# A change to a kernel

A Trainium2 kernel in raw Bass. Each change is traced through the code before it is run; then its result is given, and at the end why.

## The inputs

From the reference program:

~~~python
kernel_name = 'mk_flamingo_gated_d1_seqx_r2_16b317'
~~~

The reference program's inputs, by name, type and shape:

~~~text
x: float32 [16, 256, 1024]
ctx_1024: float32 [16, 256, 512]
mask_Bx1x2048_ff1: float32 [16, 1, 1024]
mask_Bx1x1024_ff1: float32 [16, 1, 512]
g_xattn: float32 [1]
g_ffn: float32 [1]
L0_xattn_wq: float32 [256, 256]
L0_xattn_bq: float32 [256]
L0_xattn_wk: float32 [256, 256]
L0_xattn_bk: float32 [256]
L0_xattn_wv: float32 [256, 256]
L0_xattn_bv: float32 [256]
L0_xattn_wo: float32 [256, 256]
L0_xattn_bo: float32 [256]
L0_xattn_gamma: float32 [256]
L0_xattn_beta: float32 [256]
L0_ffn_w1: float32 [1024, 1024]
L0_ffn_w3: float32 [1024, 1024]
L0_ffn_w2: float32 [1024, 1024]
L0_ffn_wr: float32 [8, 1024]
~~~

## The kernel

This version passes the check below. Parts that the changes do not touch are left out, as marked.

~~~python
from contextlib import ExitStack
import concourse.bass as bass
from concourse import mybir
ALU = mybir.AluOpType
ACT = mybir.ActivationFunctionType
AX = mybir.AxisListType
F32 = mybir.dt.float32
F16 = mybir.dt.float16
BF16 = mybir.dt.bfloat16
I32 = mybir.dt.int32
U32 = mybir.dt.uint32
RMAX = bass.bass_isa.ReduceOp.max
P = 128
NB = 16
S = 256
T = 1024
TC = 512
HD = 32
NE = 8
CH = S // P
TT = T // P
CT = TC // P
PAIRS = NB // 2
TOK = 2 * S
FT = T // P
KT = TOK // P
GROUPS = FT + 2 * KT
STAGES = 15
EPS = 1e-5
SCORE = 1.0 / float(S // 8 ** 0.5)
XS = 1024.0
WS = 1024.0
TS = 64.0
MS = 8.0
SMALL = 16 * 15
W1_TR = range(3, 7)
ROUTER_FIRST = (7, 8, 9)
ROUTER = (6, 7, 8)
H1S = 2.0 ** -16
H2S = 2.0 ** -16
def build(nc, a, out):
    ctx = ExitStack()
    def sb(name, shape, dt=F32):
        return ctx.enter_context(nc.sbuf_tensor(name, shape, dt))
    def sem(name):
        return ctx.enter_context(nc.semaphore(name))
    def need(eng, s, count):
        if isinstance(count, int) and count <= 0:
            return
        eng.wait_ge(s, count)
# ... lines 51 to 54 left out
    def first_pair(j):
        return isinstance(j, int) and j == 0
    def token_stages(j):
        return (12, 14) if first_pair(j) else (13, 14)
    with ctx:
# ... lines 60 to 68 left out
        h1_lo = sb("h1_lo", [P, FT, TOK], F16)
# ... lines 70 to 85 left out
        bv_b = act_t[:, 1, S:2 * S].rearrange("p (c n) -> p c n", c=CH)
# ... lines 87 to 96 left out
        wqk_hi = sb("wqk_hi", [P, CH, 2 * S], F16)
        wqk_lo = sb("wqk_lo", [P, CH, 2 * S], F16)
# ... lines 99 to 101 left out
        bv_hi = sb("bv_hi", [P, CH, P], F16)
        bv_lo = sb("bv_lo", [P, CH, P], F16)
        wr_t = sb("wr_t", [P, FT, 2 * NE], F16)
        acc = sb("acc", [P, FT, 2 * NE])
        ident = sb("ident", [P, P])
# ... lines 107 to 118 left out
        mvc = sb("mvc", [P, 8, 2])
        co = sb("co", [P, 4, 2])
        co2 = sb("co2", [P, 4, 2])
        coc = sb("coc", [P, 5, 8])
# ... lines 123 to 125 left out
        tg = sb("tg", [P, 2])
        wsum = sb("wsum", [P, 2, FT])
        sc = sb("sc", [P, 4, 4])
        ms = sb("ms", [P, 2, 4])
# ... lines 130 to 142 left out
        gts = sb("gts", [P, KT, 2 * NE], F16)
        acs = qkb_b[:, 0:FT * NE].rearrange("p (f n) -> p f n", f=FT)
        wrs = x_hi[0:NE, 0].rearrange("p c t -> p (c t)").bitcast(F32)
        out8 = x_lo[0:NE, 0].rearrange("p c t -> p (c t)").bitcast(F32)
        bank = [ctx.enter_context(nc.psum_tensor(f"bank{n}", [P, 512], F32)) for n in range(8)]
        att = bank[0:4]
        fbk = bank[4:6]
        rbk, abk = bank[6], bank[7]
        wbk = bank[4:8]
        x_in = [sem(f"x_in{b}") for b in range(2)]
        out_done = [sem(f"out_done{b}") for b in range(2)]
        y_in = [sem(f"y_in{b}") for b in range(2)]
        names = """mrow_in w1a_in w1b_in w3a_in w3b_in small_in
            ident_set s_zero sc_zero w_rows w_max w_all w_clamp w_bits w_scale w_tr w_hi w_lo wr_tr wr_hi wr_lo
            ws_stat ws_mv ws_var ws_rstd ws_coef ws_norm ws_tr ws_copy ws_lo
            mask_tr mask_copy mask_sq tg_set gcol_set bias_set fs_part fs_set
# ... lines 159 to 168 left out
        sm = {n: sem(n) for n in names}
# ... lines 170 to 172 left out
        wn = ub[:, 0, :].rearrange("p (w n) -> p w n", w=8)
        ws = ub[:, 1, :].rearrange("p (w n) -> p w n", w=8)
        msk = act_t[:, 0, 0:P]
        mskc = act_t[0:NB * CT, 0, P:2 * P]
        vrow = act_t[0:6, 0, 2 * P:3 * P]
        vcol = act_t[:, 1, 0:6]
        graw = act_t[:, 1, 8:10]
        smalls = [(wn[:, 2 * n:2 * n + 2, :], a[w].rearrange("(c p) n -> p c n", p=P))
                  for n, w in enumerate(("wq", "wk", "wv", "wo"))]
        smalls += [(wrs, a["wr"]), (msk, a["mask"].rearrange("q o (t p) -> (q o t) p", p=P)),
                   (mskc, a["mask_cond"].rearrange("q o (t p) -> (q o t) p", p=P)),
                   (qkb_b[:, 0:S], a["bq"].partition_broadcast(P)), (qkb_b[:, S:2 * S], a["bk"].partition_broadcast(P)),
                   (bo_b[:, :], a["bo"].partition_broadcast(P)),
# ... lines 186 to 193 left out
        def _(sp):
            def load_x(j):
                for b in range(2):
                    need(sp, out_done[b], 16 * j)
                    need(sp, sm["xs2_ready"], 2 * j + b - 1)
                    sp.dma_start(xa[b], xd[2 * j + b]).then_inc(x_in[b], 16)
            def load_y(j, b):
                need(sp, sm["e_mm"], TT * (2 * j + b - 1))
                sp.dma_start(ya[b], yd[2 * j + b]).then_inc(y_in[b], 16)
            def load_mask(q):
                need(sp, sm["xpre_ready"], q)
                sp.dma_start(mrow[:, :], a["mask"][q, 0, :].partition_broadcast(P)).then_inc(sm["mrow_in"], 16)
            def store(j):
                for b in range(2):
                    q = 2 * j + b
                    need(sp, sm["x2_ready"], 4 * q + 4)
                    sp.dma_start(od[q], xa[b]).then_inc(out_done[b], 16)
            def pair(j, last=False):
                load_x(j)
                load_mask(2 * j + 1)
                if not last:
                    load_y(j + 1, 0)
                    load_mask(2 * j + 2)
                    load_y(j + 1, 1)
                store(j)
            load_x(0)
            for dst, src in smalls[8:]:
                sp.dma_start(dst, src).then_inc(sm["small_in"], 16)
            for b in range(2):
                sp.dma_start(ya[b], yd[b]).then_inc(y_in[b], 16)
            load_mask(0)
            sp.wait_ge(sm["small_in"], SMALL)
            for w, dst in (("w1", w1n), ("w3", w3n)):
                for k in range(FT):
# ... lines 228 to 246 left out
        def _(pool):
# ... lines 248 to 260 left out
            def coefs(q, mvt, cot, n, eps, scale, what, used, mask=None):
                s_mv, s_var, s_rstd, s_coef = (sm[what + x] for x in ("_mv", "_var", "_rstd", "_coef"))
                pool.wait_ge(s_mv, q + 1)
                if used is not None:
                    need(pool, *used)
                pool.tensor_tensor(cot[:, 1, 0:n], mvt[:, 0:n, 0], minus[:, 0:n], ALU.mult)
                pool.tensor_scalar(cot[:, 0, 0:n], mvt[:, 0:n, 1], eps, scale ** -2, ALU.add, ALU.mult)\
                    .then_inc(s_var, 1)
                pool.wait_ge(s_var, q + 1)
                if mask is None:
                    pool.tensor_tensor(cot[:, 2, 0:n], cot[:, 0, 0:n], nhalf[:, 0:n], ALU.pow).then_inc(s_rstd, 1)
                else:
                    pool.tensor_tensor(cot[:, 4, 0:n], cot[:, 0, 0:n], nhalf[:, 0:n], ALU.pow)\
                        .then_inc(sm["cn_mask"], 1)
                    pool.wait_ge(sm["cn_mask"], q + 1)
                    pool.tensor_tensor(cot[:, 2, 0:n], cot[:, 4, 0:n], mask, ALU.mult).then_inc(s_rstd, 1)
                pool.wait_ge(s_rstd, q + 1)
                pool.tensor_tensor(cot[:, 3, 0:n], cot[:, 1, 0:n], cot[:, 2, 0:n], ALU.mult).then_inc(s_coef, 1)
            def largest(n, k):
                pool.wait_ge(sm["w_max"], n + 1)
                pool.partition_all_reduce(sc[:, k, 1:2], sc[:, k, 0:1], P, RMAX).then_inc(sm["w_all"], 1)
            def y_largest(j, n):
                pool.wait_ge(sm["y_max"], 2 * j + 2)
                pool.tensor_tensor(pspare[:, :], minus[:, 0:1], minus[:, 0:1], ALU.mult)
                pool.partition_all_reduce(ms[:, 1, 0:n], ms[:, 0, 0:n], P, RMAX).then_inc(sm["y_all"], 1)
            def ln1(q):
                coefs(q, mv, co, CH, EPS, XS, "ln1", (sm["xs_ready"], q))
            def x_low(q, b):
                pool.wait_ge(sm["xhi_ready"], q + 1)
                pool.tensor_tensor(x_lo[:, b], xs[b], x_hi[:, b], ALU.subtract).then_inc(sm["xlo_ready"], 1)
            def add_beta(q, b, c):
                for n in (2 * c, 2 * c + 1):
                    h = slice(TC * (n % 2), TC * (n % 2) + TC)
                    if n == 0:
                        pool.wait_ge(sm["mrow_in"], 16 * (q + 1))
                        pool.wait_ge(sm["xs_ready"], q + 1)
                        pool.wait_ge(sm["gcol_set"], 1)
                        need(pool, sm["xpre_ready"], q)
# ... lines 299 to 303 left out
                    pool.tensor_tensor(xa[b][:, c, h], xa[b][:, c, h], mtmp[:, :], ALU.add)\
                        .then_inc(sm["mtmp_step" if n < 3 else "xpre_ready"], 1)
            def attention(j, s, jn=None):
                if s == 1 and first_pair(j):
                    largest(1, 0)
                if s == 12 and jn is not None:
                    y_largest(jn, 2)
                if s in (3, 4) and not first_pair(j):
                    ln1(2 * j + s - 3)
                if s in (2, 3):
                    b = s - 2
                    pool.wait_ge(sm["sm_copy"], 2 * j + b + 1)
                    pool.tensor_tensor(u[b], bo_b[:, :].unsqueeze(1).broadcast_to([P, TT, S]),
                                       m1c[:, b, :].unsqueeze(2).broadcast_to([P, TT, S]), ALU.mult)\
                        .then_inc(sm["ub_part"], 1)
                if s in (5, 6):
                    x_low(2 * j + s - 5, s - 5)
                if s in (1, 2) and first_pair(j):
                    add_beta(s - 1, s - 1, 0)
                    add_beta(s - 1, s - 1, 1)
                if s in (7, 8):
                    b, q = s - 7, 2 * j + s - 7
                    if s == 7 and not first_pair(j):
                        add_beta(q, b, 0)
                    coefs(q, mvc, coc, TT, EPS * XS * XS, 1.0, "cn", (sm["v_ready"], TT * q), m1c[:, b, :])
                    if s == 8 and not first_pair(j):
                        add_beta(q, b, 0)
                    if not first_pair(j):
                        add_beta(q, b, 1)
                if s in (10, 11):
                    b, q = s - 10, 2 * j + s - 10
                    coefs(q, mv2, co2, CH, EPS, XS, "ln2", (sm["xs2_ready"], q))
            ln1(0)
            ln1(1)
            coefs(0, mvc, coc, 8, EPS, 1.0, "ws", None)
            pool.wait_ge(sm["w_max"], 1)
            y_largest(0, 4)
            for s in range(STAGES):
                attention(0, s, 1)
            largest(2, 1)
            with pool.Fori(0, PAIRS - 2) as i:
                for s in range(STAGES):
                    attention(i + 1, s, i + 2)
# ... lines 347 to 349 left out
        def _(pe):
            def prepare():
                pe.wait_ge(sm["ident_set"], 1)
                pe.wait_ge(sm["small_in"], SMALL)
                pe.transpose(fbk[0][:, 0:P], msk, ident[:, :])
                pe.transpose(fbk[0][:, P:P + NB * CT], mskc, ident[0:NB * CT, 0:NB * CT])
                pe.transpose(fbk[0][:, 2 * P:2 * P + 6], vrow, ident[0:6, 0:6]).then_inc(sm["mask_tr"], 1)
                for d in range(FT):
                    last = pe.transpose(fbk[1][:, NE * d:NE * d + NE], wrs[:, P * d:P * d + P], ident[0:NE, 0:NE])
                last.then_inc(sm["wr_tr"], 1)
                pe.wait_ge(sm["ws_norm"], 8)
                for n in range(3):
                    for r in range(4):
                        w, o, c = (r // 2, r % 2, n) if n < 2 else (3, r % 2, r // 2)
                        last = pe.transpose(att[n][:, P * r:P * r + P], ws[:, 2 * w + o, P * c:P * c + P], ident[:, :])
                    last.then_inc(sm["ws_tr"], 1)
                pe.wait_ge(sm["ws_copy"], 3)
                pe.wait_ge(sm["ws_lo"], 2)
                pe.wait_ge(sm["wv_lo_set"], 1)
                pe.wait_ge(sm["bv_lo_set"], 1)
            def weight(i):
                src, n = (w1n, w3n)[i // 16], i % 16
                if i == 0:
                    pe.wait_ge(sm["mask_copy"], 1)
                    pe.wait_ge(sm["wr_lo"], 1)
                if n == 0:
                    for half in "ab":
                        pe.wait_ge(sm[f"w{1 + 2 * (i // 16)}{half}_in"], 64)
                need(pe, sm["w_lo"], i - 3 if i < 16 else i - 1)
                bk = wbk[i % 4] if i < 16 else wbk[2 + i % 2]
                for r in range(4):
                    last = pe.transpose(bk[:, P * r:P * r + P], src[:, n // 2, 4 * (n % 2) + r, :], ident[:, :])
                last.then_inc(sm["w_tr"], 1)
            def project(q, b, t):
                if t == 0:
# ... lines 385 to 408 left out
                    mm = pe.matmul(att[3][:, S * g:S * g + S], sblk[:, b, g, :], wo_t[:, g, :], start=True, stop=True)
                mm.then_inc(sm["t1_mm"], 1)
            def times_value(q, b):
                pe.wait_ge(sm["t1_evac"], q + 1)
                need(pe, *((sm["sm_copy"], q + 2) if b == 0 else (sm["mt_lo"], q)))
                parts = ((wv_hi, t1_hi), (wv_hi, t1_lo), (wv_lo, t1_hi))
                for c in range(CH):
# ... lines 416 to 464 left out
            def attention(j, s, d):
                b = s % 2
                if s == 0 and d in (4, 5, 6, 7):
                    project(2 * j, 0, (4, 5, 6, 7).index(d))
                elif s == 2 and d in (3, 4, 6, 7):
                    project(2 * j + 1, 1, (3, 4, 6, 7).index(d))
                elif s in (1, 3) and d == 2:
                    scores(2 * j + s // 2, s // 2)
                elif s in (3, 4) and d == 4:
                    out_times_scores(2 * j + s - 3, s - 3)
                elif (s, d) in ((4, 0), (5, 2)):
                    times_value(2 * j + s - 4, s - 4)
                elif s in (7, 8):
                    b = s - 7
                    long_product(2 * j + b, b, d)
                elif s in (10, 11) and d % 2 == 0:
                    attention_back(2 * j + b, b, d // 2)
                elif s in token_stages(j) and d % 2 == 0:
                    b = token_stages(j).index(s)
                    tokens_transposed(2 * j + b, b, d // 2)
# ... lines 485 to 561 left out
            for s in range(STAGES):
                if s in W1_TR:
                    for i in range(4):
                        weight(4 * (s - W1_TR[0]) + i)
                for d in range(FT):
                    attention(0, s, d)
            pe.wait_ge(sm["w_lo"], 16)
# ... lines 569 to 587 left out
        def _(act):
            def normed(q, b, c_, s_coef, s_done):
                act.wait_ge(s_coef, q + 1)
                for c in range(CH):
                    ins = act.activation(xs[b][:, c, :], xa[b][:, c, :], ACT.Identity,
                                         bias=c_[:, 3, c:c + 1], scale=c_[:, 2, c:c + 1])
                ins.then_inc(s_done, 1)
            for dst, src in smalls[:8]:
                act.dma_start(dst, src).then_inc(sm["small_in"], 16)
            for b in range(2):
                normed(b, b, co, sm["ln1_coef"], sm["xs_ready"])
            act.wait_ge(sm["small_in"], SMALL)
            act.activation(tg[:, :], graw, ACT.Tanh).then_inc(sm["tg_set"], 1)
            act.wait_ge(sm["ws_coef"], 1)
            for n in range(8):
                act.activation(ws[:, n, :], wn[:, n, :], ACT.Identity, bias=coc[:, 3, n:n + 1], scale=coc[:, 2, n:n + 1])\
                    .then_inc(sm["ws_norm"], 1)
            for n in range(3):
                act.wait_ge(sm["ws_tr"], n + 1)
                if n < 2:
                    act.activation(wqk_hi[:, n, :], att[n][:, :], ACT.Copy, scale=WS).then_inc(sm["ws_copy"], 1)
                else:
                    act.activation(wo_t[:, :, :], att[n][:, :].rearrange("p (c n) -> p c n", c=CH), ACT.Copy)\
                        .then_inc(sm["ws_copy"], 1)
            act.wait_ge(sm["ws_norm"], 8)
            act.activation(wv_hi[:, :, :], ws[:, 4:6, :], ACT.Copy, scale=WS).then_inc(sm["wv_hi_set"], 1)
            act.wait_ge(sm["w_scale"], 1)
            act.wait_ge(sm["bias_set"], 1)
            act.activation(bv_hi[:, :, :], bv_b[:, :, :], ACT.Copy, scale=sc[:, 3, 2:3]).then_inc(sm["bv_hi_set"], 1)
            act.wait_ge(sm["wr_tr"], 1)
            act.activation(wr_t[:, :, 0:NE], fbk[1][:, 0:FT * NE].rearrange("p (d n) -> p d n", d=FT), ACT.Copy,
                           scale=sc[:, 2, 2:3]).then_inc(sm["wr_hi"], 1)
            def weight(i):
                dst, n, k = (w1_hi, w3_hi)[i // 16], i % 16, i // 16
                if n == 0:
                    act.wait_ge(sm["w_scale"], 2 + k)
                act.wait_ge(sm["w_tr"], 2 * (i // 2) + 2)
                bk = wbk[i % 4] if i < 16 else wbk[2 + i % 2]
                act.activation(dst[:, n // 2, 512 * (n % 2):512 * (n % 2) + 512], bk[:, :], ACT.Copy,
                               scale=sc[:, k, 2:3]).then_inc(sm["w_hi"], 1)
            def y_high(j, b):
                act.wait_ge(sm["y_scale"], j + 1)
                act.activation(y_hi[b], ya[b], ACT.Copy, scale=ysc[:, 1, b:b + 1]).then_inc(sm["y_hi_set"], 1)
            def attention(j, s):
                if s in (0, 2):
                    b, q = s // 2, 2 * j + s // 2
                    for t in range(CT):
                        act.wait_ge(sm["qk_evac"], CT * q + t + 1)
                        act.activation(qk[b][:, t, 0:S], qk[b][:, t, 0:S], ACT.Copy, scale=mcc[:, b, t:t + 1])\
                            .then_inc(sm["q_ready"], 1)
                if s in (1, 3):
                    q = 2 * j + s // 2
                    act.wait_ge(sm["sm_sub"], q + 1)
                    act.activation(dg[:, :, :], dg[:, :, :], ACT.Exp, scale=SCORE).then_inc(sm["sm_exp"], 1)
                if s in (4, 5):
                    b, q = s - 4, 2 * j + s - 4
                    act.wait_ge(sm["mt_mm"], q + 1)
                    act.activation(m_hi[:, b], att[2][:, :].rearrange("p (c n) -> p c n", c=CH), ACT.Copy,
                                   scale=MS / (WS * TS))\
                        .then_inc(sm["mt_hi"], 1)
                    act.wait_ge(sm["cb_mm"], q + 1)
                    act.activation(cb[:, b, :], att[3][:, 0:S], ACT.Copy, scale=fs[:, 4:5]).then_inc(sm["cb_evac"], 1)
                if s in (3, 4):
                    q = 2 * j + s - 3
                    act.wait_ge(sm["t1_mm"], q + 1)
                    act.activation(t1_hi[:, :, :], att[3][:, :].rearrange("p (c n) -> p c n", c=CH), ACT.Copy,
                                   scale=TS).then_inc(sm["t1_high"], 1)
                if s in (8, 9):
                    b, q = s - 8, 2 * j + s - 8
                    act.wait_ge(sm["cn_coef"], q + 1)
                    for t in range(TT):
                        act.activation(u[b][:, t, :], u[b][:, t, :], ACT.Identity, bias=coc[:, 3, t:t + 1],
                                       scale=coc[:, 2, t:t + 1]).then_inc(sm["v_ready"], 1)
                if s in token_stages(j):
                    b = token_stages(j).index(s)
                    q = 2 * j + b
                    for n in range(4):
                        act.wait_ge(sm["g_mm"], 4 * q + n + 1)
                        act.activation(xt_hi[:, 2 * n:2 * n + 2, S * b:S * b + S],
                                       att[n][:, :].rearrange("p (t n) -> p t n", t=2), ACT.Copy)\
                            .then_inc(sm["xt_hi_set"], 1)
                if s in (11, 12):
                    normed(2 * j + s - 11, s - 11, co2, sm["ln2_coef"], sm["xs2_ready"])
            def attention_late(j, s, jn=None):
                if s in (13, 14) and jn is not None:
                    y_high(jn, s - 13)
                if s in (4, 5) and not first_pair(j):
                    normed(2 * j + s - 4, s - 4, co, sm["ln1_coef"], sm["xs_ready"])
# ... lines 676 to 685 left out
            def gates(j):
                act.wait_ge(sm["rt_gap"], j + 1)
                act.activation(gd[:, 1, :], gd[:, 0, :], ACT.Exp, scale=fs[:, 2:3]).then_inc(sm["rt_exp"], 1)
# ... lines 689 to 701 left out
                    attention_late(ja, g - 1, jn)
                if g == (ROUTER_FIRST if w3 else ROUTER)[1]:
                    gates(j)
            def row_sums(k):
                for half in "ab":
                    act.wait_ge(sm[f"w{1 + 2 * k}{half}_in"], 64)
                for f in range(FT):
                    spoil = ((xt_hi, xt_lo), (h1_hi, h1_lo))[k][f // 4][:, 2 * (f % 4):2 * (f % 4) + 2, :]
                    spoil = spoil.rearrange("p a n -> p (a n)").rearrange("p (k c) -> p k c", k=FT)
                    act.activation(spoil.bitcast(BF16), (w1n, w3n)[k][:, :, f, :], ACT.Abs,
                                   accum_out=wsum[:, k, f:f + 1]).then_inc(sm["w_rows"], 1)
            for b in range(2):
                y_high(0, b)
            row_sums(0)
            for s in range(STAGES):
                if s in W1_TR:
                    for i in range(4):
                        weight(4 * (s - W1_TR[0]) + i)
                attention(0, s)
                attention_late(0, s, 1)
                if s in (4, 6):
                    b = (s - 4) // 2
                    act.wait_ge(sm["qk_mm"], CT * (b + 1))
                    act.activation(x_hi[:, b], xs[b], ACT.Copy).then_inc(sm["xhi_ready"], 1)
                if s == 6:
                    row_sums(1)
            act.wait_ge(sm["fs_set"], 1)
            for g in range(GROUPS):
                group(0, g, 1, w3=True, jn=2)
# ... lines 731 to 743 left out
        def _(dve):
            def carry():
                dve.memset(spare[:, :], 0.0)
            def y_largest(j, b):
                dve.wait_ge(y_in[b], 16 * (j + 1))
                dve.tensor_reduce(ms[:, 0, b:b + 1], ya[b], AX.XY, ALU.max, apply_absolute_value=True)\
                    .then_inc(sm["y_max"], 1)
            def y_scale(j):
                dve.wait_ge(sm["y_all"], j + 1)
                dve.tensor_scalar(ysc[:, 0, :], ms[:, 1, 0:2], 1e-30, None, ALU.max).then_inc(sm["y_clamp"], 1)
                dve.wait_ge(sm["y_clamp"], j + 1)
                si = ysc[:, :, :].bitcast(I32)
                dve.tensor_scalar(si[:, 0, :], si[:, 0, :], 0x7F800000, None, ALU.bitwise_and)\
                    .then_inc(sm["y_bits"], 1)
                dve.wait_ge(sm["y_bits"], j + 1)
                dve.tensor_scalar(si[:, 1, :], si[:, 0, :], -1.0, float(268 << 23), ALU.mult, ALU.add)
                dve.tensor_scalar(si[:, 2, :], si[:, 0, :], -float(24 << 23), None, ALU.add).then_inc(sm["y_scale"], 1)
            def y_low(j, b):
                dve.wait_ge(sm["y_hi_set"], 2 * j + b + 1)
                dve.scalar_tensor_tensor(out=y_lo[b], in0=ya[b], scalar=ysc[:, 1, b:b + 1], in1=y_hi[b],
                                         op0=ALU.mult, op1=ALU.subtract).then_inc(sm["y_split"], 1)
            def powers(n, ks, src):
                dve.tensor_scalar(sc[:, ks, 0], src, 1e-30, None, ALU.max).then_inc(sm["w_clamp"], 1)
                dve.wait_ge(sm["w_clamp"], n + 1)
                si = sc[:, ks, :].bitcast(I32)
                dve.tensor_scalar(si[:, :, 0], si[:, :, 0], 0x7F800000, None, ALU.bitwise_and)\
                    .then_inc(sm["w_bits"], 1)
                dve.wait_ge(sm["w_bits"], n + 1)
                dve.tensor_scalar(si[:, :, 2], si[:, :, 0], -1.0, float(268 << 23), ALU.mult, ALU.add)
                dve.tensor_scalar(si[:, :, 3], si[:, :, 0], -float(14 << 23), None, ALU.add)\
                    .then_inc(sm["w_scale"], 1)
                dve.wait_ge(sm["w_scale"], n + 1)
            def scale_of(n, k):
                dve.tensor_reduce(sc[:, k, 0:1], wsum[:, k, :], AX.X, ALU.max,
                                  apply_absolute_value=True).then_inc(sm["w_max"], 1)
                dve.wait_ge(sm["w_all"], n)
                powers(n, slice(k, k + 1), sc[:, k, 1:2])
            def prepare():
                dve.wait_ge(sm["small_in"], SMALL)
                for n in range(8):
                    ins = dve.bn_stats(bst2[:, n, :], wn[:, n, :])
                ins.then_inc(sm["ws_stat"], 1)
                dve.wait_ge(sm["ws_stat"], 1)
                for n in range(8):
                    ins = dve.bn_aggr(mvc[:, n, :], bst2[:, n, :])
                ins.then_inc(sm["ws_mv"], 1)
                dve.wait_ge(sm["mask_tr"], 1)
                dve.tensor_copy(vcol, fbk[0][:, 2 * P:2 * P + 6])
                dve.tensor_copy(mtab[:, :, 0:16], fbk[0][:, 0:P].rearrange("p (j n) -> p j n", j=PAIRS))
                dve.tensor_copy(mtab[:, :, 48:56], fbk[0][:, P:P + 64].rearrange("p (j n) -> p j n", j=PAIRS))\
                    .then_inc(sm["mask_copy"], 1)
                dve.wait_ge(sm["mask_copy"], 1)
                dve.tensor_tensor(mtab[:, :, 16:32], mtab[:, :, 0:16], mtab[:, :, 0:16], ALU.mult)
                dve.tensor_tensor(mtab[:, :, 48:56], mtab[:, :, 48:56], mtab[:, :, 48:56], ALU.mult)\
                    .then_inc(sm["mask_sq"], 1)
                dve.wait_ge(sm["mask_sq"], 1)
                dve.tensor_scalar(mtab[:, :, 32:48], mtab[:, :, 16:32], 1.0 / MS, None, ALU.mult)\
                    .then_inc(sm["mask_sq"], 1)
                dve.wait_ge(sm["mask_sq"], 2)
                dve.wait_ge(sm["tg_set"], 1)
                dve.tensor_scalar(gcol[:, :, :], vcol[:, 2:6].rearrange("p (a c) -> p a c", a=2),
                                  tg[:, 0:1], None, ALU.mult).then_inc(sm["gcol_set"], 1)
                dve.tensor_scalar(bo_b[:, :], bo_b[:, :], XS, None, ALU.mult)
                dve.wait_ge(sm["s_zero"], 1)
                for g in range(CH):
                    ins = dve.tensor_scalar(bv_b[:, g, :], bv_b[:, g, :], vcol[:, g:g + 1], None, ALU.mult)
                ins.then_inc(sm["bias_set"], 1)
                dve.wait_ge(sm["bias_set"], 1)
                dve.wait_ge(sm["sc_zero"], 1)
                dve.tensor_reduce(ms[0:NE, 0, 2:3], wrs, AX.X, ALU.max, apply_absolute_value=True)
                dve.tensor_reduce(ms[:, 0, 3:4], vcol[:, 0:CH], AX.X, ALU.max, apply_absolute_value=True)\
                    .then_inc(sm["w_max"], 1)
                for b in range(2):
                    y_largest(0, b)
                for n in range(2):
                    dve.wait_ge(sm["ws_copy"], n + 1)
                    dve.scalar_tensor_tensor(out=wqk_lo[:, n, :], in0=att[n][:, :], scalar=WS, in1=wqk_hi[:, n, :],
                                             op0=ALU.mult, op1=ALU.subtract).then_inc(sm["ws_lo"], 1)
                dve.wait_ge(sm["wv_hi_set"], 1)
                dve.scalar_tensor_tensor(out=wv_lo[:, :, :], in0=ws[:, 4:6, :], scalar=WS, in1=wv_hi[:, :, :],
                                         op0=ALU.mult, op1=ALU.subtract).then_inc(sm["wv_lo_set"], 1)
                y_scale(0)
                powers(0, slice(2, 4), ms[:, 1, 2:4])
                dve.tensor_scalar(fs[:, 4:5], sc[:, 3, 3:4], XS / TS, None, ALU.mult).then_inc(sm["cb_scale"], 1)
                dve.wait_ge(sm["bv_hi_set"], 1)
                dve.scalar_tensor_tensor(out=bv_lo[:, :, :], in0=bv_b[:, :, :], scalar=sc[:, 3, 2:3], in1=bv_hi[:, :, :],
                                         op0=ALU.mult, op1=ALU.subtract).then_inc(sm["bv_lo_set"], 1)
                dve.wait_ge(sm["wr_hi"], 1)
                dve.scalar_tensor_tensor(out=wr_t[:, :, NE:2 * NE],
                                         in0=fbk[1][:, 0:FT * NE].rearrange("p (d n) -> p d n", d=FT),
                                         scalar=sc[:, 2, 2:3], in1=wr_t[:, :, 0:NE], op0=ALU.mult, op1=ALU.subtract)\
                    .then_inc(sm["wr_lo"], 1)
            def weight_scale(k):
                dve.wait_ge(sm["w_rows"], FT * (k + 1))
                scale_of(1 + k, k)
                scales(k)
            def weight(i):
                (hi, lo), n, k = ((w1_hi, w1_lo), (w3_hi, w3_lo))[i // 16], i % 16, i // 16
                at = slice(512 * (n % 2), 512 * (n % 2) + 512)
                bk = wbk[i % 4] if i < 16 else wbk[2 + i % 2]
                dve.wait_ge(sm["w_hi"], i + 1)
                dve.scalar_tensor_tensor(out=lo[:, n // 2, at], in0=bk[:, :], scalar=sc[:, k, 2:3],
                                         in1=hi[:, n // 2, at], op0=ALU.mult, op1=ALU.subtract)\
                    .then_inc(sm["w_lo"], 1)
            def scales(k):
                if k == 0:
                    dve.tensor_scalar(fs[:, 0:1], sc[:, 0, 3:4], 0.5 / XS, None, ALU.mult)
                    dve.tensor_scalar(fs[:, 2:3], sc[:, 2, 3:4], 1.0 / XS, None, ALU.mult).then_inc(sm["fs_set"], 1)
                else:
                    dve.tensor_scalar(fs[:, 1:2], sc[:, 0, 3:4], sc[:, 1, 3:4], 1 / (4 * XS * H1S), ALU.mult, ALU.mult)\
                        .then_inc(sm["fs_part"], 1)
                    dve.wait_ge(sm["fs_part"], 1)
                    dve.tensor_scalar(fs[:, 3:4], fs[:, 1:2], tg[:, 1:2], 1 / H2S, ALU.mult, ALU.mult)\
                        .then_inc(sm["fs_set"], 1)
            def ln1(j, b):
                q = 2 * j + b
                dve.wait_ge(x_in[b], 16 * (j + 1))
                need(dve, sm[("ln2_mv", "ln1_mv")[b]], q)
                for n in range(4):
                    ins = dve.bn_stats(bst[:, n, :], xa[b][:, n // 2, TC * (n % 2):TC * (n % 2) + TC])
                ins.then_inc(sm["ln1_stat"], 1)
                dve.wait_ge(sm["ln1_stat"], q + 1)
                need(dve, sm["ln1_coef"], q)
                carry()
                for c in range(CH):
                    ins = dve.bn_aggr(mv[:, c, :], bst[:, 2 * c:2 * c + 2, :])
                ins.then_inc(sm["ln1_mv"], 1)
# ... lines 871 to 947 left out
            def masks(j):
                need(dve, sm["cn_coef"], 2 * j)
                need(dve, sm["q_ready"], 2 * CT * j)
                dve.tensor_copy(mcur[:, :], mtab[:, j, :]).then_inc(sm["mcur_set"], 1)
                dve.wait_ge(sm["mcur_set"], j + 1)
            def attention(j, s):
                if s in (0, 2):
                    b, q = s // 2, 2 * j + s // 2
                    for t in range(CT):
                        dve.wait_ge(sm["qk_mm"], CT * q + t + 1)
                        dve.scalar_tensor_tensor(out=qk[b][:, t, :], in0=att[t][:, :], scalar=ysc[:, 2, b:b + 1],
                                                 in1=qkb_b[:, :], op0=ALU.mult, op1=ALU.add).then_inc(sm["qk_evac"], 1)
                if s in (1, 3):
                    softmax(2 * j + s // 2, s // 2)
                if s == 4:
                    m_low(2 * j, 0)
                if s in (3, 4):
                    q = 2 * j + s - 3
                    dve.wait_ge(sm["t1_high"], q + 1)
                    dve.scalar_tensor_tensor(out=t1_lo[:, :, :], in0=att[3][:, :].rearrange("p (c n) -> p c n", c=CH),
                                             scalar=TS, in1=t1_hi[:, :, :], op0=ALU.mult, op1=ALU.subtract)\
                        .then_inc(sm["t1_evac"], 1)
                if s in (3, 4) and not first_pair(j):
                    ln1(j, s - 3)
                if s in (5, 6):
                    bias_tiles(2 * j + s - 5, s - 5)
                if s in (5, 6) and not first_pair(j):
                    x_high(2 * j + s - 5, s - 5)
                if s == 5:
                    m_low(2 * j + 1, 1)
                if s in (7, 8):
                    attention_out(2 * j + s - 7, s - 7)
                if s in (10, 11):
                    residual(2 * j + s - 10, s - 10)
                if s in token_stages(j):
                    b = token_stages(j).index(s)
                    q = 2 * j + b
                    for n in range(4):
                        dve.wait_ge(sm["xt_hi_set"], 4 * q + n + 1)
                        dve.tensor_tensor(xt_lo[:, 2 * n:2 * n + 2, S * b:S * b + S],
                                          att[n][:, :].rearrange("p (t n) -> p t n", t=2),
                                          xt_hi[:, 2 * n:2 * n + 2, S * b:S * b + S], ALU.subtract)\
                            .then_inc(sm["xt_lo_set"], 1)
            def y_next(j, s):
                if s in (10, 11):
                    y_largest(j, s - 10)
                if s == 13:
                    y_scale(j)
                if s == 14:
                    for b in range(2):
                        y_low(j, b)
# ... lines 999 to 1083 left out
                dve.wait_ge(sm["acc_ready"], PAIRS + 1 + h)
                dve.tensor_tensor(acs[:, blocks, :], acc[:, blocks, 0:NE], acc[:, blocks, NE:2 * NE], ALU.add)\
                    .then_inc(sm["acs_set"], 1)
            ln1(0, 0)
            ln1(0, 1)
            prepare()
            for b in range(2):
                y_low(0, b)
            masks(0)
            for s in range(STAGES):
                if s in W1_TR:
                    for i in range(4):
                        weight(4 * (s - W1_TR[0]) + i)
                attention(0, s)
                y_next(1, s)
                if s == 0:
                    weight_scale(0)
                if s == 12:
                    weight_scale(1)
            for g in range(GROUPS):
                group(0, g, 1, w3=True, jn=2)
# ... lines 1105 to 1121 left out
_INS = {"x": "x", "ctx": "ctx_1024", "mask": "mask_Bx1x2048_ff1", "mask_cond": "mask_Bx1x1024_ff1",
# ... lines 1123 to 1127 left out
def kernel(**inputs):
# ... lines 1129 to 1134 left out
    for short, name in _INS.items():
        v = _np.ascontiguousarray(inputs[name])
        arrays[f"in_{short}_dram"] = v
        aps[short] = nc.dram_tensor(f"in_{short}_dram", v.shape, _mybir.dt.from_np(v.dtype), kind="ExternalInput").ap()
    out = nc.dram_tensor("out_0_dram", (NB, S, T), _mybir.dt.from_np(_np.dtype("float32")), kind="ExternalOutput").ap()
# ... lines 1140 to 1143 left out
~~~

## The check

Each version is built for the chip and then run in the instruction-level simulator with its race detector on. The run must end, and the outputs must be finite and agree with the reference within bounds. A version can fail by a data race, a semaphore race, a deadlock, NaN or inf, wrong values, a read of memory that it has not written, or a refusal by the build. The simulator fills memory that was never written with NaN and refuses most reads of bytes that still belong to an earlier tile.

## Change 1, to the kernel above

~~~diff
--- before.py
+++ after.py
@@ -32,8 +32,8 @@
 WS = 1024.0
 TS = 64.0
 MS = 8.0
-SMALL = 16 * 15
-W1_TR = range(3, 7)
+SMALL = 16 * 11
+W1_TR = (4, 5, 6, 9)
 ROUTER_FIRST = (7, 8, 9)
 ROUTER = (6, 7, 8)
 H1S = 2.0 ** -16
@@ -143,6 +143,7 @@
         gts = sb("gts", [P, KT, 2 * NE], F16)
         acs = qkb_b[:, 0:FT * NE].rearrange("p (f n) -> p f n", f=FT)
         wrs = x_hi[0:NE, 0].rearrange("p c t -> p (c t)").bitcast(F32)
+        wrf = h1_lo[0:NE, 0:4, :].rearrange("p a n -> p (a n)").bitcast(F32)
         out8 = x_lo[0:NE, 0].rearrange("p c t -> p (c t)").bitcast(F32)
         bank = [ctx.enter_context(nc.psum_tensor(f"bank{n}", [P, 512], F32)) for n in range(8)]
         att = bank[0:4]
@@ -152,7 +153,7 @@
         x_in = [sem(f"x_in{b}") for b in range(2)]
         out_done = [sem(f"out_done{b}") for b in range(2)]
         y_in = [sem(f"y_in{b}") for b in range(2)]
-        names = """mrow_in w1a_in w1b_in w3a_in w3b_in small_in
+        names = """wn_in mrow_in w1a_in w1b_in w3a_in w3b_in small_in
             ident_set s_zero sc_zero w_rows w_max w_all w_clamp w_bits w_scale w_tr w_hi w_lo wr_tr wr_hi wr_lo
             ws_stat ws_mv ws_var ws_rstd ws_coef ws_norm ws_tr ws_copy ws_lo
             mask_tr mask_copy mask_sq tg_set gcol_set bias_set fs_part fs_set
@@ -177,9 +178,9 @@
         vrow = act_t[0:6, 0, 2 * P:3 * P]
         vcol = act_t[:, 1, 0:6]
         graw = act_t[:, 1, 8:10]
-        smalls = [(wn[:, 2 * n:2 * n + 2, :], a[w].rearrange("(c p) n -> p c n", p=P))
-                  for n, w in enumerate(("wq", "wk", "wv", "wo"))]
-        smalls += [(wrs, a["wr"]), (msk, a["mask"].rearrange("q o (t p) -> (q o t) p", p=P)),
+        mats = [(wn[:, 2 * n:2 * n + 2, :], a[w].rearrange("(c p) n -> p c n", p=P))
+                for n, w in enumerate(("wq", "wk", "wv", "wo"))]
+        smalls = [(wrf, a["wr"]), (msk, a["mask"].rearrange("q o (t p) -> (q o t) p", p=P)),
                    (mskc, a["mask_cond"].rearrange("q o (t p) -> (q o t) p", p=P)),
                    (qkb_b[:, 0:S], a["bq"].partition_broadcast(P)), (qkb_b[:, S:2 * S], a["bk"].partition_broadcast(P)),
                    (bo_b[:, :], a["bo"].partition_broadcast(P)),
@@ -216,11 +217,11 @@
                     load_mask(2 * j + 2)
                     load_y(j + 1, 1)
                 store(j)
-            load_x(0)
-            for dst, src in smalls[8:]:
-                sp.dma_start(dst, src).then_inc(sm["small_in"], 16)
             for b in range(2):
                 sp.dma_start(ya[b], yd[b]).then_inc(y_in[b], 16)
+            load_x(0)
+            for dst, src in smalls[4:]:
+                sp.dma_start(dst, src).then_inc(sm["small_in"], 16)
             load_mask(0)
             sp.wait_ge(sm["small_in"], SMALL)
             for w, dst in (("w1", w1n), ("w3", w3n)):
@@ -279,10 +280,13 @@
             def largest(n, k):
                 pool.wait_ge(sm["w_max"], n + 1)
                 pool.partition_all_reduce(sc[:, k, 1:2], sc[:, k, 0:1], P, RMAX).then_inc(sm["w_all"], 1)
-            def y_largest(j, n):
+            def y_largest(j):
                 pool.wait_ge(sm["y_max"], 2 * j + 2)
                 pool.tensor_tensor(pspare[:, :], minus[:, 0:1], minus[:, 0:1], ALU.mult)
-                pool.partition_all_reduce(ms[:, 1, 0:n], ms[:, 0, 0:n], P, RMAX).then_inc(sm["y_all"], 1)
+                pool.partition_all_reduce(ms[:, 1, 0:2], ms[:, 0, 0:2], P, RMAX).then_inc(sm["y_all"], 1)
+            def small_largest():
+                pool.wait_ge(sm["w_max"], 1)
+                pool.partition_all_reduce(ms[:, 1, 2:4], ms[:, 0, 2:4], P, RMAX).then_inc(sm["w_all"], 1)
             def ln1(q):
                 coefs(q, mv, co, CH, EPS, XS, "ln1", (sm["xs_ready"], q))
             def x_low(q, b):
@@ -304,10 +308,14 @@
                     pool.tensor_tensor(xa[b][:, c, h], xa[b][:, c, h], mtmp[:, :], ALU.add)\
                         .then_inc(sm["mtmp_step" if n < 3 else "xpre_ready"], 1)
             def attention(j, s, jn=None):
-                if s == 1 and first_pair(j):
+                if s == 0 and first_pair(j):
+                    small_largest()
+                if s == 3 and first_pair(j):
                     largest(1, 0)
+                if s == 9 and first_pair(j):
+                    largest(2, 1)
                 if s == 12 and jn is not None:
-                    y_largest(jn, 2)
+                    y_largest(jn)
                 if s in (3, 4) and not first_pair(j):
                     ln1(2 * j + s - 3)
                 if s in (2, 3):
@@ -333,14 +341,12 @@
                 if s in (10, 11):
                     b, q = s - 10, 2 * j + s - 10
                     coefs(q, mv2, co2, CH, EPS, XS, "ln2", (sm["xs2_ready"], q))
+            coefs(0, mvc, coc, 8, EPS, 1.0, "ws", None)
+            y_largest(0)
             ln1(0)
             ln1(1)
-            coefs(0, mvc, coc, 8, EPS, 1.0, "ws", None)
-            pool.wait_ge(sm["w_max"], 1)
-            y_largest(0, 4)
             for s in range(STAGES):
                 attention(0, s, 1)
-            largest(2, 1)
             with pool.Fori(0, PAIRS - 2) as i:
                 for s in range(STAGES):
                     attention(i + 1, s, i + 2)
@@ -350,23 +356,21 @@
         def _(pe):
             def prepare():
                 pe.wait_ge(sm["ident_set"], 1)
-                pe.wait_ge(sm["small_in"], SMALL)
-                pe.transpose(fbk[0][:, 0:P], msk, ident[:, :])
-                pe.transpose(fbk[0][:, P:P + NB * CT], mskc, ident[0:NB * CT, 0:NB * CT])
-                pe.transpose(fbk[0][:, 2 * P:2 * P + 6], vrow, ident[0:6, 0:6]).then_inc(sm["mask_tr"], 1)
-                for d in range(FT):
-                    last = pe.transpose(fbk[1][:, NE * d:NE * d + NE], wrs[:, P * d:P * d + P], ident[0:NE, 0:NE])
-                last.then_inc(sm["wr_tr"], 1)
                 pe.wait_ge(sm["ws_norm"], 8)
                 for n in range(3):
                     for r in range(4):
                         w, o, c = (r // 2, r % 2, n) if n < 2 else (3, r % 2, r // 2)
                         last = pe.transpose(att[n][:, P * r:P * r + P], ws[:, 2 * w + o, P * c:P * c + P], ident[:, :])
                     last.then_inc(sm["ws_tr"], 1)
+                pe.wait_ge(sm["small_in"], SMALL)
+                pe.transpose(fbk[0][:, 0:P], msk, ident[:, :])
+                pe.transpose(fbk[0][:, P:P + NB * CT], mskc, ident[0:NB * CT, 0:NB * CT])
+                pe.transpose(fbk[0][:, 2 * P:2 * P + 6], vrow, ident[0:6, 0:6]).then_inc(sm["mask_tr"], 1)
+                for d in range(FT):
+                    last = pe.transpose(fbk[1][:, NE * d:NE * d + NE], wrf[:, P * d:P * d + P], ident[0:NE, 0:NE])
+                last.then_inc(sm["wr_tr"], 1)
                 pe.wait_ge(sm["ws_copy"], 3)
                 pe.wait_ge(sm["ws_lo"], 2)
-                pe.wait_ge(sm["wv_lo_set"], 1)
-                pe.wait_ge(sm["bv_lo_set"], 1)
             def weight(i):
                 src, n = (w1n, w3n)[i // 16], i % 16
                 if i == 0:
@@ -409,6 +413,9 @@
                     mm = pe.matmul(att[3][:, S * g:S * g + S], sblk[:, b, g, :], wo_t[:, g, :], start=True, stop=True)
                 mm.then_inc(sm["t1_mm"], 1)
             def times_value(q, b):
+                if first_pair(q):
+                    pe.wait_ge(sm["wv_lo_set"], 1)
+                    pe.wait_ge(sm["bv_lo_set"], 1)
                 pe.wait_ge(sm["t1_evac"], q + 1)
                 need(pe, *((sm["sm_copy"], q + 2) if b == 0 else (sm["mt_lo"], q)))
                 parts = ((wv_hi, t1_hi), (wv_hi, t1_lo), (wv_lo, t1_hi))
@@ -562,7 +569,7 @@
             for s in range(STAGES):
                 if s in W1_TR:
                     for i in range(4):
-                        weight(4 * (s - W1_TR[0]) + i)
+                        weight(4 * W1_TR.index(s) + i)
                 for d in range(FT):
                     attention(0, s, d)
             pe.wait_ge(sm["w_lo"], 16)
@@ -592,12 +599,10 @@
                     ins = act.activation(xs[b][:, c, :], xa[b][:, c, :], ACT.Identity,
                                          bias=c_[:, 3, c:c + 1], scale=c_[:, 2, c:c + 1])
                 ins.then_inc(s_done, 1)
-            for dst, src in smalls[:8]:
+            for dst, src in mats:
+                act.dma_start(dst, src).then_inc(sm["wn_in"], 16)
+            for dst, src in smalls[:4]:
                 act.dma_start(dst, src).then_inc(sm["small_in"], 16)
-            for b in range(2):
-                normed(b, b, co, sm["ln1_coef"], sm["xs_ready"])
-            act.wait_ge(sm["small_in"], SMALL)
-            act.activation(tg[:, :], graw, ACT.Tanh).then_inc(sm["tg_set"], 1)
             act.wait_ge(sm["ws_coef"], 1)
             for n in range(8):
                 act.activation(ws[:, n, :], wn[:, n, :], ACT.Identity, bias=coc[:, 3, n:n + 1], scale=coc[:, 2, n:n + 1])\
@@ -611,12 +616,6 @@
                         .then_inc(sm["ws_copy"], 1)
             act.wait_ge(sm["ws_norm"], 8)
             act.activation(wv_hi[:, :, :], ws[:, 4:6, :], ACT.Copy, scale=WS).then_inc(sm["wv_hi_set"], 1)
-            act.wait_ge(sm["w_scale"], 1)
-            act.wait_ge(sm["bias_set"], 1)
-            act.activation(bv_hi[:, :, :], bv_b[:, :, :], ACT.Copy, scale=sc[:, 3, 2:3]).then_inc(sm["bv_hi_set"], 1)
-            act.wait_ge(sm["wr_tr"], 1)
-            act.activation(wr_t[:, :, 0:NE], fbk[1][:, 0:FT * NE].rearrange("p (d n) -> p d n", d=FT), ACT.Copy,
-                           scale=sc[:, 2, 2:3]).then_inc(sm["wr_hi"], 1)
             def weight(i):
                 dst, n, k = (w1_hi, w3_hi)[i // 16], i % 16, i // 16
                 if n == 0:
@@ -702,29 +701,46 @@
                     attention_late(ja, g - 1, jn)
                 if g == (ROUTER_FIRST if w3 else ROUTER)[1]:
                     gates(j)
-            def row_sums(k):
+            def small_high():
+                act.wait_ge(sm["w_scale"], 1)
+                act.wait_ge(sm["bias_set"], 1)
+                act.activation(bv_hi[:, :, :], bv_b[:, :, :], ACT.Copy, scale=sc[:, 3, 2:3]).then_inc(sm["bv_hi_set"], 1)
+                act.wait_ge(sm["wr_tr"], 1)
+                act.activation(wr_t[:, :, 0:NE], fbk[1][:, 0:FT * NE].rearrange("p (d n) -> p d n", d=FT), ACT.Copy,
+                               scale=sc[:, 2, 2:3]).then_inc(sm["wr_hi"], 1)
+            def row_sums(k, fs_):
                 for half in "ab":
                     act.wait_ge(sm[f"w{1 + 2 * k}{half}_in"], 64)
-                for f in range(FT):
+                for f in fs_:
                     spoil = ((xt_hi, xt_lo), (h1_hi, h1_lo))[k][f // 4][:, 2 * (f % 4):2 * (f % 4) + 2, :]
                     spoil = spoil.rearrange("p a n -> p (a n)").rearrange("p (k c) -> p k c", k=FT)
                     act.activation(spoil.bitcast(BF16), (w1n, w3n)[k][:, :, f, :], ACT.Abs,
                                    accum_out=wsum[:, k, f:f + 1]).then_inc(sm["w_rows"], 1)
             for b in range(2):
                 y_high(0, b)
-            row_sums(0)
+            act.wait_ge(sm["small_in"], SMALL)
+            act.activation(tg[:, :], graw, ACT.Tanh).then_inc(sm["tg_set"], 1)
+            for b in range(2):
+                normed(b, b, co, sm["ln1_coef"], sm["xs_ready"])
             for s in range(STAGES):
                 if s in W1_TR:
                     for i in range(4):
-                        weight(4 * (s - W1_TR[0]) + i)
+                        weight(4 * W1_TR.index(s) + i)
                 attention(0, s)
                 attention_late(0, s, 1)
                 if s in (4, 6):
                     b = (s - 4) // 2
                     act.wait_ge(sm["qk_mm"], CT * (b + 1))
                     act.activation(x_hi[:, b], xs[b], ACT.Copy).then_inc(sm["xhi_ready"], 1)
+                if s == 0:
+                    row_sums(0, range(0, 2))
+                if s == 1:
+                    small_high()
+                    row_sums(0, range(2, 5))
+                if s == 2:
+                    row_sums(0, range(5, FT))
                 if s == 6:
-                    row_sums(1)
+                    row_sums(1, range(FT))
             act.wait_ge(sm["fs_set"], 1)
             for g in range(GROUPS):
                 group(0, g, 1, w3=True, jn=2)
@@ -773,20 +789,23 @@
                 dve.tensor_scalar(si[:, :, 3], si[:, :, 0], -float(14 << 23), None, ALU.add)\
                     .then_inc(sm["w_scale"], 1)
                 dve.wait_ge(sm["w_scale"], n + 1)
-            def scale_of(n, k):
-                dve.tensor_reduce(sc[:, k, 0:1], wsum[:, k, :], AX.X, ALU.max,
-                                  apply_absolute_value=True).then_inc(sm["w_max"], 1)
-                dve.wait_ge(sm["w_all"], n)
-                powers(n, slice(k, k + 1), sc[:, k, 1:2])
-            def prepare():
-                dve.wait_ge(sm["small_in"], SMALL)
+            def weights_ready():
+                dve.wait_ge(sm["sc_zero"], 1)
+                dve.wait_ge(sm["wn_in"], 64)
                 for n in range(8):
                     ins = dve.bn_stats(bst2[:, n, :], wn[:, n, :])
                 ins.then_inc(sm["ws_stat"], 1)
                 dve.wait_ge(sm["ws_stat"], 1)
+                carry()
                 for n in range(8):
                     ins = dve.bn_aggr(mvc[:, n, :], bst2[:, n, :])
                 ins.then_inc(sm["ws_mv"], 1)
+            def qk_low():
+                for n in range(2):
+                    dve.wait_ge(sm["ws_copy"], n + 1)
+                    dve.scalar_tensor_tensor(out=wqk_lo[:, n, :], in0=att[n][:, :], scalar=WS, in1=wqk_hi[:, n, :],
+                                             op0=ALU.mult, op1=ALU.subtract).then_inc(sm["ws_lo"], 1)
+            def mask_tables():
                 dve.wait_ge(sm["mask_tr"], 1)
                 dve.tensor_copy(vcol, fbk[0][:, 2 * P:2 * P + 6])
                 dve.tensor_copy(mtab[:, :, 0:16], fbk[0][:, 0:P].rearrange("p (j n) -> p j n", j=PAIRS))
@@ -800,6 +819,7 @@
                 dve.tensor_scalar(mtab[:, :, 32:48], mtab[:, :, 16:32], 1.0 / MS, None, ALU.mult)\
                     .then_inc(sm["mask_sq"], 1)
                 dve.wait_ge(sm["mask_sq"], 2)
+            def biases():
                 dve.wait_ge(sm["tg_set"], 1)
                 dve.tensor_scalar(gcol[:, :, :], vcol[:, 2:6].rearrange("p (a c) -> p a c", a=2),
                                   tg[:, 0:1], None, ALU.mult).then_inc(sm["gcol_set"], 1)
@@ -808,21 +828,15 @@
                 for g in range(CH):
                     ins = dve.tensor_scalar(bv_b[:, g, :], bv_b[:, g, :], vcol[:, g:g + 1], None, ALU.mult)
                 ins.then_inc(sm["bias_set"], 1)
-                dve.wait_ge(sm["bias_set"], 1)
                 dve.wait_ge(sm["sc_zero"], 1)
-                dve.tensor_reduce(ms[0:NE, 0, 2:3], wrs, AX.X, ALU.max, apply_absolute_value=True)
+                dve.tensor_reduce(ms[0:NE, 0, 2:3], wrf, AX.X, ALU.max, apply_absolute_value=True)
                 dve.tensor_reduce(ms[:, 0, 3:4], vcol[:, 0:CH], AX.X, ALU.max, apply_absolute_value=True)\
                     .then_inc(sm["w_max"], 1)
-                for b in range(2):
-                    y_largest(0, b)
-                for n in range(2):
-                    dve.wait_ge(sm["ws_copy"], n + 1)
-                    dve.scalar_tensor_tensor(out=wqk_lo[:, n, :], in0=att[n][:, :], scalar=WS, in1=wqk_hi[:, n, :],
-                                             op0=ALU.mult, op1=ALU.subtract).then_inc(sm["ws_lo"], 1)
                 dve.wait_ge(sm["wv_hi_set"], 1)
                 dve.scalar_tensor_tensor(out=wv_lo[:, :, :], in0=ws[:, 4:6, :], scalar=WS, in1=wv_hi[:, :, :],
                                          op0=ALU.mult, op1=ALU.subtract).then_inc(sm["wv_lo_set"], 1)
-                y_scale(0)
+            def small_low():
+                dve.wait_ge(sm["w_all"], 1)
                 powers(0, slice(2, 4), ms[:, 1, 2:4])
                 dve.tensor_scalar(fs[:, 4:5], sc[:, 3, 3:4], XS / TS, None, ALU.mult).then_inc(sm["cb_scale"], 1)
                 dve.wait_ge(sm["bv_hi_set"], 1)
@@ -833,9 +847,13 @@
                                          in0=fbk[1][:, 0:FT * NE].rearrange("p (d n) -> p d n", d=FT),
                                          scalar=sc[:, 2, 2:3], in1=wr_t[:, :, 0:NE], op0=ALU.mult, op1=ALU.subtract)\
                     .then_inc(sm["wr_lo"], 1)
+            def row_largest(k):
+                dve.wait_ge(sm["w_rows"], FT * (k + 1))
+                dve.tensor_reduce(sc[:, k, 0:1], wsum[:, k, :], AX.X, ALU.max,
+                                  apply_absolute_value=True).then_inc(sm["w_max"], 1)
             def weight_scale(k):
-                dve.wait_ge(sm["w_rows"], FT * (k + 1))
-                scale_of(1 + k, k)
+                dve.wait_ge(sm["w_all"], k + 2)
+                powers(k + 1, slice(k, k + 1), sc[:, k, 1:2])
                 scales(k)
             def weight(i):
                 (hi, lo), n, k = ((w1_hi, w1_lo), (w3_hi, w3_lo))[i // 16], i % 16, i // 16
@@ -1084,20 +1102,32 @@
                 dve.wait_ge(sm["acc_ready"], PAIRS + 1 + h)
                 dve.tensor_tensor(acs[:, blocks, :], acc[:, blocks, 0:NE], acc[:, blocks, NE:2 * NE], ALU.add)\
                     .then_inc(sm["acs_set"], 1)
+            weights_ready()
+            for b in range(2):
+                y_largest(0, b)
             ln1(0, 0)
             ln1(0, 1)
-            prepare()
+            qk_low()
+            y_scale(0)
+            mask_tables()
             for b in range(2):
                 y_low(0, b)
             masks(0)
+            biases()
             for s in range(STAGES):
                 if s in W1_TR:
                     for i in range(4):
-                        weight(4 * (s - W1_TR[0]) + i)
+                        weight(4 * W1_TR.index(s) + i)
                 attention(0, s)
                 y_next(1, s)
-                if s == 0:
+                if s == 1:
+                    small_low()
+                if s == 2:
+                    row_largest(0)
+                if s == 3:
                     weight_scale(0)
+                if s == 8:
+                    row_largest(1)
                 if s == 12:
                     weight_scale(1)
             for g in range(GROUPS):
~~~

### Trace

1. The diff in order.
- Constants: `SMALL` becomes 16 * 11, `W1_TR` becomes (4, 5, 6, 9).
- `wrf` is a new view over `h1_lo[0:NE, 0:4, :]`.
- `wn_in` is a new semaphore. `mats` is split from `smalls`.
- SP: `ya` loads first, then `load_x(0)`, then `smalls[4:]`.
- Pool: `y_largest` reduces two columns, `small_largest` reduces `ms[:, 0, 2:4]`. `largest(1, 0)` moves to s=3 and `largest(2, 1)` to s=9. The ws coefs and `y_largest(0)` precede ln1.
- PE: weight transposes into att[0..2] precede the mask and router transposes into fbk. The `wv_lo_set` and `bv_lo_set` waits move to `times_value`. The `weight` index changes.
- ACT: `mats` load on `wn_in`, `normed` and tanh come after `y_high`, `small_high` runs at s=1, `row_sums(0)` is spread over s=0..2.
- DVE: `prepare` is split up, `small_low` at s=1, `row_largest` at s=2 and s=8, `weight_scale` at s=3 and s=12.

2. Load counts. Formerly there were 15 DMAs: four matrices and eleven others. ACT issues `smalls[:4]` and SP `smalls[4:]`, which cover all eleven once, so 176 is exact. `mats` gives 4 * 16 = 64, the value in `dve.wait_ge(sm["wn_in"], 64)`. Every wait on the two asks for the full sum, so no partial DMA increments can satisfy it.

3. `wrf` shape. Four rows of TOK=512 F16 are 2048 halves, or 1024 F32, on 8 partitions. `wr` is [8, 1024], and `wrf[:, P*d:P*d+P]` for d=7 ends at 1024. Who overwrites it? `row_sums(1, ...)` spoils `h1_hi`, `h1_lo` at ACT s=6. By then ACT passed `wr_tr` (PE reads done) and `w_scale` 1, whose DVE chain follows the Pool wait for `w_max` 1, raised after the `wrf` reduce. `row_sums(0)` spoils only xt buffers. Both readers are covered.

4. Does DVE still know that the small data landed? It no longer waits `small_in`. `mask_tables` waits `mask_tr`, raised by PE after `pe.wait_ge(sm["small_in"], SMALL)`. `bo_b`, `bv_b`, `qkb_b` and `wrf` are all touched after that. `wn` is read after `wn_in`; ACT reads it after `ws_coef`, which follows `ws_mv`. Closed.

5. Start-up cycle? DVE: stats, `y_largest` (`y_max` 2), `ln1(0,0)`, `ln1(0,1)`. The latter needs `ln1_coef` 1. Pool does ws coefs, `y_largest(0)`, `ln1(0)`, so that arrives. Pool `ln1(1)` then waits `xs_ready` 1, from ACT after `y_high`, which needs `y_scale` 1. DVE reaches `y_scale(0)` after `qk_low`, which needs `ws_copy` 2. ACT raises that from PE transposes after `ws_norm` 8, and `ws_norm` needs only `ws_coef`. No link returns to `ln1(1)`. ACT second `normed` gets `ln1_coef` 2 afterwards.

6. Then DVE `mask_tables` takes `mask_tr`; PE raises it after the third `ws_tr` group, with no wait on DVE first. `y_low` takes `y_hi_set` 2. `biases` takes `tg_set`, placed after `y_high`, and `wv_hi_set`. `tg_set` does not wait for DVE beyond `y_scale`. No cycle.

7. Counters. `w_max`: `biases` 1, `row_largest(0)` 2, `row_largest(1)` 3; Pool waits 1, 2, 3. `w_all`: small 1, then 2, 3; DVE waits 1, k+2 = 2 and 3. `powers` runs with n = 0, 1, 2, so `w_clamp`, `w_bits` and `w_scale` reach 1, 2, 3 against n+1. ACT waits `w_scale` 2+k before scaling weights, matching. `w_rows` totals 2 + 3 + 3 = 8, later 16.

8. Stage 1. DVE does softmax, then `small_low` waits `w_all` 1; Pool gave that at s=0. ACT finishes Exp, its first row sums at s=0 needing only w1 DMAs, then `small_high` takes `w_scale` 1, `bias_set` and `wr_tr`. DVE takes `bv_hi_set` and `wr_hi`. Progress holds. The removed `bias_set` self-wait guarded `bv_b`; ACT waits `bias_set` and DVE reads `bv_b` only after `bv_hi_set`.

9. Stages 2 and 3. DVE `row_largest(0)` waits `w_rows` 8, ACT s=2. Pool `largest(1, 0)` sits after `add_beta(1, 1, ...)`, which needs `mrow_in` 32. Could that mask load depend on DVE past s=3? `load_mask(1)` needs `xpre_ready` 1, from Pool s=1. Its place in SP's first pair is left out; the printed `pair` puts it before the y load. The printed lines show no cycle. `largest` stands before the Pool wait for `sm_copy` 2. DVE `weight_scale(0)` at s=3 then feeds weights at s=4.

10. Weight indices: `W1_TR.index(s)` gives 0..3 for stages 4, 5, 6, 9, so i covers 0..15 on PE, ACT and DVE alike. Each engine puts these before its attention of the stage. For i=15 PE needs `w_lo` 12, done at stage 6. Bank reuse: i=4 waits `w_lo` 1. Weight 0 waits `wr_lo`, so fbk[1] is free of ACT and DVE readers. ACT reads it first and DVE after `wr_hi`, so no bank conflict. The Trainium skill says two engines on one bank and quadrant at once raise PSUM_COLLISION; these waits keep them apart.

11. Does `row_sums(1)` at s=6 now run before w1 transposes end at s=9? It reads `w3n` after the w3 DMAs, which follow w1's in one SP loop. The loop body and the buffers' declarations are partly left out; whether `w3n` or its load waits on w1 is not printed. `h1` spoil is untouched by w1 weights. `largest(2, 1)` at s=9 waits `w_max` 3, raised by DVE s=8 after ACT s=6. It has no need of stage-9 output.

12. `times_value(0, 0)`: `first_pair(q)` is true at q=0, so PE waits `wv_lo_set` and `bv_lo_set` before the first V product; q=1 follows on the same queue. `bv_lo_set` comes after DVE's write of `fs[:, 4:5]`, and ACT reads that only after `cb_mm`. `att` banks are still guarded by `ws_copy` 3 and `ws_lo` 2.

13. Shared storage. `ws[:, 4:6]` lies in `ub[:, 1]`; DVE reads it in `biases`, before softmax, while Pool writes `u[1]` only at `sm_copy` 2. `bv_b` lives in `act_t` until stage 1. `ms` columns: `sc_zero` is now waited in `weights_ready`, before `y_largest` writes columns 0 and 1. `small_largest` touches columns 2 and 3 only.

14. Weighing: counts, cycles and moved reads close on printed lines. The riskiest new access is `wrf` in `h1_lo`, closed by `wr_tr` and the `w_max`/`w_scale` chain. The residual doubt is the hidden SP order and w3 storage. The forecast is that the check passes.

Verdict before the run: it passes the check (chance of passing: 75 in 100).

### Result

The version passed the check. It also gave the right result on a Trainium2 chip.

## Why change 1 passed

A near version failed with a data race:

~~~text
RaceCondition: Single-core race (core 0)
WRITE(ms) without proper synchronization with prior op WRITE(ms) which is Pool instruction #9, but this WRITE is only synchronized with Pool instructions through #4.
Prior Instruction I-200 :  PL Memset out=[dt.float32@ms_set:[[8, 128], [1, 8]]] mode=Const constant=0  update:S[sc_zero]++1
Current Instruction I-4581 : DVE TensorReduce wait:S[y_in0]>=16 out=[dt.float32@ms_set:[[8, 128], [1, 1]]] in=[dt.float32@x_lo_set:[[2048, 128], [512, 2], [1, 512]]] op=AluOpType.max axis=AxisListType.XY apply_absolute_value=True  update:S[y_max]++1
~~~

From that version to this one:

~~~diff
--- before.py
+++ after.py
@@ -144,4 +144,5 @@
         acs = qkb_b[:, 0:FT * NE].rearrange("p (f n) -> p f n", f=FT)
         wrs = x_hi[0:NE, 0].rearrange("p c t -> p (c t)").bitcast(F32)
+        wrf = h1_lo[0:NE, 0:4, :].rearrange("p a n -> p (a n)").bitcast(F32)
         out8 = x_lo[0:NE, 0].rearrange("p c t -> p (c t)").bitcast(F32)
         bank = [ctx.enter_context(nc.psum_tensor(f"bank{n}", [P, 512], F32)) for n in range(8)]
@@ -180,5 +181,5 @@
         mats = [(wn[:, 2 * n:2 * n + 2, :], a[w].rearrange("(c p) n -> p c n", p=P))
                 for n, w in enumerate(("wq", "wk", "wv", "wo"))]
-        smalls = [(wrs, a["wr"]), (msk, a["mask"].rearrange("q o (t p) -> (q o t) p", p=P)),
+        smalls = [(wrf, a["wr"]), (msk, a["mask"].rearrange("q o (t p) -> (q o t) p", p=P)),
                    (mskc, a["mask_cond"].rearrange("q o (t p) -> (q o t) p", p=P)),
                    (qkb_b[:, 0:S], a["bq"].partition_broadcast(P)), (qkb_b[:, S:2 * S], a["bk"].partition_broadcast(P)),
@@ -367,5 +368,5 @@
                 pe.transpose(fbk[0][:, 2 * P:2 * P + 6], vrow, ident[0:6, 0:6]).then_inc(sm["mask_tr"], 1)
                 for d in range(FT):
-                    last = pe.transpose(fbk[1][:, NE * d:NE * d + NE], wrs[:, P * d:P * d + P], ident[0:NE, 0:NE])
+                    last = pe.transpose(fbk[1][:, NE * d:NE * d + NE], wrf[:, P * d:P * d + P], ident[0:NE, 0:NE])
                 last.then_inc(sm["wr_tr"], 1)
                 pe.wait_ge(sm["ws_copy"], 3)
@@ -790,4 +791,5 @@
                 dve.wait_ge(sm["w_scale"], n + 1)
             def weights_ready():
+                dve.wait_ge(sm["sc_zero"], 1)
                 dve.wait_ge(sm["wn_in"], 64)
                 for n in range(8):
@@ -828,5 +830,5 @@
                 ins.then_inc(sm["bias_set"], 1)
                 dve.wait_ge(sm["sc_zero"], 1)
-                dve.tensor_reduce(ms[0:NE, 0, 2:3], wrs, AX.X, ALU.max, apply_absolute_value=True)
+                dve.tensor_reduce(ms[0:NE, 0, 2:3], wrf, AX.X, ALU.max, apply_absolute_value=True)
                 dve.tensor_reduce(ms[:, 0, 3:4], vcol[:, 0:CH], AX.X, ALU.max, apply_absolute_value=True)\
                     .then_inc(sm["w_max"], 1)
~~~

The easiest place to break was `ms`. Pool zeroes it with a memset that raises `sc_zero`, and DVE's `y_largest(0, b)` then writes `ms[:, 0, b:b + 1]`. In the kernel before the change, `prepare` waited `dve.wait_ge(sm["sc_zero"], 1)` ahead of every `ms` reduce, `y_largest` included. The change moves `y_largest` up to follow `weights_ready()`, while the old wait stays in `biases`, which runs later. This version is free of the `ms` race because `weights_ready` opens with its own `dve.wait_ge(sm["sc_zero"], 1)`.

The near version lacks that line. Its message names the pair: I-200, the Pool Memset of `ms_set` that updates `sc_zero`, and I-4581, the DVE TensorReduce waiting only on `y_in0` and updating `y_max`. DVE was synchronized with Pool only through #4, and the memset is #9. The deciding rule comes from the message: a write needs an ordering to the earlier write on another engine. A memset landing late could zero the maximum; that was not run on a chip.

The move from `wrs` to `wrf` is a separate difference that the message does not mention. The printed lines guard `wrf`: PE reads it before raising `wr_tr`, DVE reduces it before `w_max` 1, and `row_sums(1, range(FT))` spoils `h1_lo` only after ACT passed `small_high`.

The trace in hindsight. The forecast was right. Step 13 holds the deciding check: "`sc_zero` is now waited in `weights_ready`, before `y_largest` writes columns 0 and 1". The last step instead called `wrf` the riskiest access, while the near run shows that the `ms` wait was a place that did break. Step 9 rested on the left-out SP order of the first pair and step 11 on the left-out `w3n` storage and load lines; the pass settles these for the simulated run, and the chip run gave the right result.

To carry over. When start-up work is moved ahead of the block that held its waits, check for each moved write that a wait on the other engine's initializing memset still comes before it.
